# A change to a kernel

A Trainium2 kernel in raw Bass. Each change is traced through the code before it is run; then its result is given, and at the end why.

## The inputs

From the reference program:

~~~python
kernel_name = 'mk_xattn_seq_d2_seqx_r8_d16588'
_drawn_inputs = setup_inputs
def setup_inputs(seed: int=0):
    np.random.seed(seed)
    _w = jnp.asarray
    def _rec_inputs():
        import jax
        import jax.numpy as jnp
        _rk = jax.random.key(seed)
        x = -0.0002928 + 1 * jax.random.normal(jax.random.fold_in(_rk, 1), (8, 100, 128), jnp.float32)
        _lenS = 100 - jax.random.randint(jax.random.fold_in(_rk, 7), (8,), 0, max(1, 100 // 4) + 1, jnp.int32)
        _lenS2 = 1444 - jax.random.randint(jax.random.fold_in(_rk, 8), (8,), 0, max(1, 1444 // 4) + 1, jnp.int32)
        _ctx_1024P = jax.random.normal(jax.random.fold_in(_rk, 11), (8, 16, 128), jnp.float32)
        _ctx_1024c = jax.random.dirichlet(jax.random.fold_in(_rk, 511), 0.3 * jnp.ones((16,), jnp.float32), (8, 1444))
        _ctx_1024t = jnp.einsum('bsk,bkd->bsd', _ctx_1024c, _ctx_1024P)
        _ctx_1024t = _ctx_1024t * jax.lax.rsqrt(jnp.mean(jnp.square(_ctx_1024t)) + 1e-12) * 0.953939
        ctx_1024 = -1.39393e-06 + 0.999914 * (_ctx_1024t + 0.3 * jax.random.normal(jax.random.fold_in(_rk, 611), (8, 1444, 128), jnp.float32))
        return (x, ctx_1024)
    x, ctx_1024 = _rec_inputs()
    def _L0_xattn_setup():
        import jax, jax.numpy as jnp
        import numpy as np
        B, Q, KV = (2, 256, 256)
        D_MODEL = 128
        N_HEADS = 16
        D_KV = 64
        EPS = 1e-06
        key = jax.random.key(seed)
        ks = jax.random.split(key, 7)
        s = 0.02
        return {'hidden_states': jax.random.normal(ks[0], (B, Q, D_MODEL), jnp.float32), 'key_value_states': jax.random.normal(ks[1], (B, KV, D_MODEL), jnp.float32), 'wq': jax.random.normal(ks[2], (D_MODEL, N_HEADS * D_KV), jnp.float32) * s, 'wk': jax.random.normal(ks[3], (D_MODEL, N_HEADS * D_KV), jnp.float32) * s, 'wv': jax.random.normal(ks[4], (D_MODEL, N_HEADS * D_KV), jnp.float32) * s, 'wo': jax.random.normal(ks[5], (N_HEADS * D_KV, D_MODEL), jnp.float32) * s, 'norm_w': jnp.ones((D_MODEL,), jnp.float32)}
    _L0_xattn_all = _L0_xattn_setup()
    _L0_xattn_in = {k: v for k, v in _L0_xattn_all.items() if k in ('wq', 'wk', 'wv', 'wo', 'norm_w')}
    del _L0_xattn_all
    def _L1_xattn_setup():
        import jax, jax.numpy as jnp
        import numpy as np
        B, SR, SF, D = (8, 256, 256, 128)
        key = jax.random.key(seed)
        k1, k2 = jax.random.split(key)
        H_real = jax.random.normal(k1, (B, SR, D), dtype=jnp.float32)
        H_fake = jax.random.normal(k2, (B, SF, D), dtype=jnp.float32)
        return {'H_real': H_real, 'H_fake': H_fake}
    _L1_xattn_all = _L1_xattn_setup()
    _L1_xattn_in = {k: v for k, v in _L1_xattn_all.items() if k in ()}
    del _L1_xattn_all
    return {'x': x, 'ctx_1024': ctx_1024, 'L0_xattn_wq': _L0_xattn_in['wq'], 'L0_xattn_wk': _L0_xattn_in['wk'], 'L0_xattn_wv': _L0_xattn_in['wv'], 'L0_xattn_wo': _L0_xattn_in['wo'], 'L0_xattn_norm_w': _L0_xattn_in['norm_w']}
def setup_inputs(seed=0):
    import zlib
    import numpy as np
    out = dict(_drawn_inputs(seed))
    spreads = {'L0_xattn_norm_w': (1.0, 0.6)}
    factors = {'L0_xattn_wq': 2.854, 'L0_xattn_wk': 2.956}
    for name, (base, spread) in spreads.items():
        noise = np.random.default_rng([zlib.crc32(name.encode()), seed]).standard_normal(out[name].shape)
        drawn = base * np.exp(spread * noise) if base else spread * noise
        out[name] = jnp.asarray(drawn.astype(out[name].dtype))
    for name, factor in factors.items():
        out[name] = (out[name] * factor).astype(out[name].dtype)
    return out
~~~

## The kernel

This version passes the check below. Parts that the changes do not touch are left out, as marked.

~~~python
from contextlib import ExitStack
import concourse.bass as bass
from concourse import mybir
F32 = mybir.dt.float32
F32R = mybir.dt.float32r
ALU = mybir.AluOpType
ACT = mybir.ActivationFunctionType
AX = mybir.AxisListType
EPS = 1e-6
DH = 64
P = 128
QD = 32
def bass_two_cross_attentions(nc, x, ctx_in, wq, wk, wv, wo, norm_w, out):
    B, Q, D = x.shape
    S = ctx_in.shape[1]
    H = wq.shape[1] // DH
    HP = H // 2
    R = H * Q
    FULL = S // P
    TAIL = S - FULL * P
    TW = TAIL + 1
    MAIN = FULL * P
    SLOTS = FULL + 1
    RUN = SLOTS * QD
    assert D == P and 3 * TW <= P and R % 2 == 0 and B % 2 == 0 and R == 12 * P + 64 and Q > 96
    LATE = -1
    ITEMS = [0, 1, 2, 3, 4, 5, 6, 7, 8, 9, LATE, 12, 10, 11]
    STEPS = len(ITEMS)
    NG = STEPS // 2
    ODD = ITEMS.index(LATE) // 2
    CHUNKS = [(0, 512), (512, 512), (1024, S - 1024)]
    NC = len(CHUNKS)
    TURN_SLOTS = [(0, 4), (4, 4), (8, 3)]
    DMA_LAG, HI_LAG, LO_LAG, PV_LAG = 3, 5, 5, 7
    STASHED = [1, 3, 6]
    TOTAL = STEPS * B + 2 * ODD + PV_LAG + 2
    LAST_LATE = STEPS * B + ITEMS.index(LATE)
    def item_at(step):
        b, s = divmod(step, STEPS)
        if step < 0 or b > B:
            return None
        item = ITEMS[s]
        return item if (1 <= b if item == LATE else b < B) else None
    def rows(item):
        return Q if item == LATE else min(P, R - P * item)
    def quadrants(item):
        return 2 if rows(item) <= 2 * QD else 4
    UPTO = []
    for step in range(STEPS * (B + 1)):
        UPTO.append((UPTO[-1] if UPTO else 0) + (item_at(step) is not None))
    def upto(step):
        return 0 if step < 0 else UPTO[min(step, len(UPTO) - 1)]
    GROUPS = [(b, g) for b in range(B + 1) for g in range(NG)
              if item_at(STEPS * b + 2 * g) is not None or item_at(STEPS * b + 2 * g + 1) is not None]
    def group_at(step, lag):
        b, s = divmod(step - lag, STEPS)
        return ((b, s // 2) if (b, s // 2) in GROUPS else None), s % 2
    def number(group):
        return GROUPS.index(group)
    def tiles(group, piece):
        b, g = group
        there = [t for t in range(2) if item_at(STEPS * b + 2 * g + t) is not None
                 and quadrants(item_at(STEPS * b + 2 * g + t)) > 2 * piece]
        return (there[0], len(there)) if there else None
    PIECES = [(group, piece) for group in GROUPS for piece in range(2) if tiles(group, piece)]
    def pieces_to(group, piece=1):
        return len([k for k in PIECES if k <= (group, piece)])
    def moves(group, piece):
        if group[1] in STASHED:
            return 4 * piece
        return 8 if tiles(group, piece) else 0
    def landed_value(group, piece):
        same = [k for k in GROUPS if number(k) % 2 == number(group) % 2 and k <= group]
        return 16 * sum(moves(k, piece) for k in same)
    def stashes(group):
        return len([k for k in GROUPS if k[1] in STASHED and k <= group])
    UNITS = []
    for b, g in GROUPS:
        if g != ODD:
            UNITS.append(("pair", b, g))
        else:
            if b >= 1:
                UNITS.append(("late", b - 1, g))
            if b < B:
                UNITS.append(("last", b, g))
    def unit_no(unit):
        return UNITS.index(unit) + 1
    def last_unit_no(group):
        b, g = group
        if g != ODD:
            return unit_no(("pair", b, g))
        return unit_no(("last", b, g)) if b < B else unit_no(("late", b - 1, g))
    def product_at(step):
        group, half = group_at(step, PV_LAG)
        if group is None:
            return None
        b, g = group
        if g != ODD:
            return ("pair", b, g), half, 2
        unit = ("late", b - 1, g) if half == 0 else ("last", b, g)
        return (unit, 0, 1) if unit in UNITS else None
    def finished_at(step):
        had = product_at(step - 1)
        return had[0] if had is not None and had[1] == had[2] - 1 else None
    OUT_HEADS = {(4, "B"): range(0, 4), (5, "B"): range(4, 8), (6, "B"): range(8, 12), (7, "A"): range(12, 16)}
    OUT_STEP = 7
    ROW_STEP = 8
    FIN_STEP = 4
    CTX_STEPS = [11, 12, 13]
    ODD_PAIRS = {(2, "A"): 0, (3, "A"): 1, (8, "B"): 2, (9, "A"): 3, (10, "A"): 4, (10, "B"): 5}
    EVEN_PAIRS = {(0, "A"): 6, (1, "A"): 7}
    SPLIT_STEPS = [4, 5]
    SPLIT_SLOTS = [(0, 6), (6, 11)]
    LO_STEPS = [5, 6]
    CTX0_LO_STEPS = [1, 2]
    STACK_STEP = 4
    LOAD_STEP = 7
    STORE_STEP = 5
    def bank_uses(step, place):
        b, s = divmod(step, STEPS)
        if b == 0:
            if place == "A" and s < HP - 1:
                yield "pair", 0, s + 1
        elif b % 2 == 1:
            if (s, place) in ODD_PAIRS and b + 1 < B:
                yield "pair", b + 1, ODD_PAIRS[s, place]
        elif (s, place) in EVEN_PAIRS and b < B:
            yield "pair", b, EVEN_PAIRS[s, place]
        if (s, place) == (FIN_STEP, "A") and b >= 2:
            yield "final", b - 2, 0
        if (s, place) == (OUT_STEP, "A") and 1 <= b <= B:
            yield "out", b - 1, 0
        if (s, place) == (ROW_STEP, "A") and 1 <= b <= B:
            yield "rows", b - 1, 0
        if s in CTX_STEPS and place == "A" and b + 1 < B:
            yield "ctx", b + 1, CTX_STEPS.index(s)
    USES = [use for step in range(TOTAL) for place in "AB" for use in bank_uses(step, place)]
    def use_no(use):
        return USES.index(use) + 1
    HI_USES = [use for use in USES if use[0] in ("pair", "ctx")]
    def hi_no(use):
        return HI_USES.index(use) + 1
    def head_cols(h):
        at = (h % 2) * HP + h // 2
        return slice(P * at, P * (at + 1))
    stash = nc.dram_tensor("stashed_blocks", [2, P, 4, 2 * RUN], F32).ap()
    with ExitStack() as stack:
        def sb(name, shape, dt=F32):
            return stack.enter_context(nc.sbuf_tensor(name, shape, dt))
        def sem(name):
            return stack.enter_context(nc.semaphore(name))
        ident = sb("ident", [P, P])
        lo_rows = sb("lo_rows", [P, 1])
        hi_rows = sb("hi_rows", [P, 1])
        norm_col = sb("norm_col", [P, 1])
        x_T = sb("x_T", [P, B * Q])
        xn_T = sb("xn_T", [P, B * Q])
        wqk = sb("wqk", [P, H * D])
        wvo = sb("wvo", [P, H * D])
        q_hi = sb("q_hi", [P, 2, R], F32R)
        q_lo = sb("q_lo", [P, 2, R], F32R)
        ctx_raw = sb("ctx_raw", [P, SLOTS, D])
        c_hi = [sb(f"c_hi{i}", [P, SLOTS, D], F32R) for i in range(2)]
        c_lo = [sb(f"c_lo{i}", [P, FULL, D], F32R) for i in range(2)]
# ... lines 165 to 168 left out
        tails = [sb(f"tails{i}", [P, P]) for i in range(2)]
        neg_max = sb("neg_max", [P, STEPS])
        sums = sb("sums", [P, STEPS])
        late_rinv = sb("late_rinv", [P, 1])
        ones_rows = sb("ones_rows", [P, D])
# ... lines 174 to 181 left out
        result = sb("result", [P, D])
        blocks = sb("blocks", [P, 2, 4, 2, SLOTS, QD])
        with ExitStack() as early:
            def staged(name, shape):
                return early.enter_context(nc.sbuf_tensor(name, shape, F32))
# ... lines 187 to 197 left out
            wvT = staged("wvT", [P, HP * D])
        turned_p = sb("turned_p", [P, 5, 8, SLOTS, QD], F32R)
        LO_REGIONS = [0, 1, 3]
        HI_REGIONS = [2, 4]
        def lo_region(group):
            return LO_REGIONS[number(group) % 3]
        def hi_region(group):
            return HI_REGIONS[number(group) % 2]
        def ps(name, banks):
            return stack.enter_context(nc.psum_tensor(name, [P, banks, 512], F32))
# ... lines 208 to 210 left out
        WQK_BANKS = [(0, ps_s[:, 0]), (2, ps_s[:, 2]), (1, ps_o[:, 0]), (3, ps_s[:, 4])]
        PAIR0_BANK = ps_s[:, 0]
        CTX0_BANKS = [ps_s[:, 4], ps_s[:, 5], ps_s[:, 3]]
        WEIGHT_BANKS = [ps_s[:, 4], ps_s[:, 5]]
        WVT_STEPS = {1: 0, 2: 1}
        WVO_STEPS = {3: 0, 4: 1, 5: 2, 6: 3}
# ... lines 217 to 238 left out
        xT_copied = sem("xT_copied")
        xnT_copied = sem("xnT_copied")
        wvT_turned = sem("wvT_turned")
        wvT_copied = sem("wvT_copied")
        wvo_made = sem("wvo_made")
        wvo_ready = sem("wvo_ready")
        ctx0_turned = sem("ctx0_turned")
        ctx0_hi = sem("ctx0_hi")
        ctx0_lo = sem("ctx0_lo")
        pair0_made = sem("pair0_made")
        pair0_hi = sem("pair0_hi")
        pair0_lo = sem("pair0_lo")
        scored = sem("scored")
        maxed = sem("maxed")
        exped = sem("exped")
        tail_hi = sem("tail_hi")
        tail_split = sem("tail_split")
        block_turned = sem("block_turned")
        stashed = sem("stashed")
        landed = [[sem(f"landed{piece}_{i}") for i in range(2)] for piece in range(2)]
        rounded = sem("rounded")
        remainder = sem("remainder")
        product = sem("product")
        product_part = sem("product_part")
        product_out = sem("product_out")
        narrow_raw = sem("narrow_raw")
        ones_begun = sem("ones_begun")
        ones_ready = sem("ones_ready")
        inverted = sem("inverted")
        late_inverted = sem("late_inverted")
        bank_made = sem("bank_made")
        bank_hi = sem("bank_hi")
        bank_read = sem("bank_read")
        c_hi_done = sem("c_hi_done")
        c_lo_done = sem("c_lo_done")
        stack_steps = sem("stack_steps")
        tail_masked = sem("tail_masked")
# ... lines 276 to 279 left out
        def need(eng, semaphore, value):
            if value > 0:
                eng.wait_ge(semaphore, value)
        def of_pair(q, j):
            return q[:, :, 2 * Q * j:2 * Q * (j + 1)].rearrange("p a (h q) -> p h a q", h=2)
        def in_bank(bank):
            return bank[:, 0:4 * Q].rearrange("p (h a q) -> p h a q", h=2, a=2)
        def cT_main(cT, c):
            j0, nj = TURN_SLOTS[c]
            return cT[:, 0:MAIN].rearrange("p (b j i) -> p j b i", b=4, i=QD)[:, j0:j0 + nj]
        def ps_main(bank, c):
            return bank[:, 0:P * TURN_SLOTS[c][1]].rearrange("p (j b i) -> p j b i", b=4, i=QD)
        def cT_tail(cT):
            return cT[:, MAIN:S]
        def ps_tail(bank):
            return bank[:, P * TURN_SLOTS[NC - 1][1]:P * TURN_SLOTS[NC - 1][1] + TAIL]
        def score_tile(step, m):
            at = NC * (step % 2)
            return ps_s[0:m, at:at + NC, :].rearrange("p b n -> p (b n)")[:, 0:S]
        def move(group, a, k):
            t0, nt = tiles(group, a // 2)
            src = blocks[QD * a:QD * (a + 1), number(group) % 2, k, t0:t0 + nt, :, :]
            dst = turned_p[QD * k:QD * (k + 1), lo_region(group), 2 * a + t0:2 * a + t0 + nt, :, :]
            return dst.rearrange("p t s j -> p (t s j)").bitcast(F32), src.rearrange("p t s j -> p (t s j)")
        def of_piece(region, group, piece, n):
            t0, nt = tiles(group, piece)
            return turned_p[:, region].rearrange("p (a t) s j -> p a t (s j)", t=2)[
                :, 2 * piece:2 * piece + 2, t0:t0 + nt, 0:n]
        block = stack.enter_context(nc.Block())
        @block.sync
        def _(sp):
            def load_ctx(b):
                main = ctx_in[b:b + 1, 0:MAIN, :].rearrange("a (p j) d -> p (a j) d", j=FULL)
                sp.dma_start(ctx_raw[:, 0:FULL, :], main).then_inc(ctx_loaded, 16)
                for k in range(3):
                    sp.dma_start(ctx_raw[k * TW:k * TW + TAIL, FULL, :], ctx_in[b, MAIN:S, :])\
                        .then_inc(ctx_loaded, 16)
            sp.dma_start(x_rows[0:Q, :, :], x.rearrange("b q d -> q b d")).then_inc(x_loaded, 16)
            for i in range(2):
                half = slice(512 * i, 512 * (i + 1))
                sp.dma_start(wq_sb[:, half], wq[:, half]).then_inc(wq_loaded[i], 16)
                sp.dma_start(wk_sb[:, half], wk[:, half]).then_inc(wk_loaded[i], 16)
                if i == 0:
                    sp.dma_start(norm_col[:, :], norm_w.rearrange("(d a) -> d a", a=1)).then_inc(norm_loaded, 16)
                    sp.wait_ge(consts_begun, 1)
                    load_ctx(0)
            sp.dma_start(wv_sb[:, :], wv).then_inc(wvo_loaded, 16)
            sp.dma_start(wo_sb[:, :, :], wo.rearrange("(g e) d -> e g d", e=P)).then_inc(wvo_loaded, 16)
            def spread(group):
                b, g = group
                n = number(group)
                sp.wait_ge(block_turned, 2 * upto(STEPS * b + 2 * g + 1))
                if n >= 3:
                    sp.wait_ge(product, last_unit_no(GROUPS[n - 3]))
                elif n == 2:
                    sp.wait_ge(wvo_ready, 4)
                elif n == 0:
                    sp.wait_ge(wqk_ready, 4)
                    sp.wait_ge(xT_copied, 2)
                if g in STASHED:
                    put_away(group)
                    return
                for a in range(4):
                    for k in range(4):
                        if tiles(group, a // 2) is not None:
                            sp.dma_start(*move(group, a, k)).then_inc(landed[a // 2][n % 2], 16)
            def put_away(group):
                at = stashes(group)
                if at > 2:
                    had = [k for k in GROUPS if k[1] in STASHED][at - 3]
                    sp.wait_ge(landed[1][number(had) % 2], landed_value(had, 1))
                sp.dma_start(stash[at % 2].rearrange("p k n -> p (k n)"),
                             blocks[:, number(group) % 2, :, :, :, :].rearrange("p k t s j -> p (k t s j)"))\
                    .then_inc(stashed, 16)
            def bring_back(group):
                at = stashes(group)
                sp.wait_ge(stashed, 16 * at)
                for k in range(4):
                    src = stash[at % 2, :, k, :].rearrange("(a i) n -> i a n", a=4)
                    dst = turned_p[QD * k:QD * (k + 1), lo_region(group), :, :, :]
                    sp.dma_start(dst.rearrange("p (a t) s j -> p a (t s j)", t=2).bitcast(F32), src)\
                        .then_inc(landed[1][number(group) % 2], 16)
            for step in range(TOTAL):
                b, s = divmod(step, STEPS)
                group, half = group_at(step, DMA_LAG)
                if group is not None and half == 0:
                    spread(group)
                elif group is not None and group[1] in STASHED:
                    bring_back(group)
                if s == LOAD_STEP and b + 1 < B:
                    if b:
                        sp.wait_ge(bank_made, use_no(("ctx", b, NC - 1)))
                    else:
                        sp.wait_ge(ctx0_turned, NC)
                    sp.wait_ge(c_lo_done, 2 * (b + 1))
                    sp.wait_ge(stack_steps, 3 * (b + 1))
                    load_ctx(b + 1)
                if s == STORE_STEP and b >= 2:
                    sp.wait_ge(bank_read, use_no(("final", b - 2, 0)))
                    sp.dma_start(out[b - 2, :, :], result[0:Q, :]).then_inc(stored, 16)
            sp.wait_ge(bank_read, use_no(("final", B - 1, 0)))
            sp.dma_start(out[B - 1, :, :], result[0:Q, :]).then_inc(stored, 16)
            sp.wait_ge(stored, 16 * B)
        @block.gpsimd
        def _(pool):
            pool.memset(ident[:, :], 0.0).then_inc(ident_begun, 1)
            pool.wait_ge(ident_begun, 1)
# ... lines 387 to 411 left out
            def stack_tail(b):
                raw = ctx_raw[:, FULL, :]
                dst = c_hi[b % 2][:, FULL, :]
                pool.tensor_copy(tail_a[:, :].bitcast(F32R), raw).then_inc(stack_steps, 1)
                pool.wait_ge(stack_steps, 3 * b + 1)
                pool.tensor_tensor(dst, raw, tail_a[:, :], ALU.subtract).then_inc(stack_steps, 1)
                pool.wait_ge(stack_steps, 3 * b + 2)
                pool.tensor_scalar(tail_a[:, :], tail_a[:, :], hi_rows[:, 0:1], None, ALU.mult)\
                    .then_inc(tail_masked, 1)
                pool.tensor_scalar(dst, dst.bitcast(F32), lo_rows[:, 0:1], None, ALU.mult)\
                    .then_inc(tail_masked, 1)
                pool.wait_ge(tail_masked, 2 * (b + 1))
                pool.tensor_tensor(dst, tail_a[:, :], dst.bitcast(F32), ALU.add)\
                    .then_inc(stack_steps, 1)
            pool.wait_ge(ctx_loaded, 16 * 4)
            stack_tail(0)
            def split_tail(step):
                item = item_at(step)
                if item is None:
                    return
                m, k = rows(item), upto(step)
                t = tails[step % 2]
                src = probs[step % 2][0:m, MAIN:S + 1]
                pool.wait_ge(inverted, k)
                for c in range(2):
                    pool.tensor_copy(t[0:m, c * TW:(c + 1) * TW].bitcast(F32R), src).then_inc(tail_hi, 1)
                pool.wait_ge(tail_hi, 2 * k)
                pool.tensor_tensor(t[0:m, 2 * TW:3 * TW].bitcast(F32R), src, t[0:m, 0:TW],
                                   ALU.subtract).then_inc(tail_split, 1)
            def take_remainder(group, piece):
                if group is None or tiles(group, piece) is None:
                    return
                lo = of_piece(lo_region(group), group, piece, FULL * QD)
                hi = of_piece(hi_region(group), group, piece, FULL * QD)
                pool.wait_ge(rounded, pieces_to(group, piece))
                pool.tensor_tensor(lo, lo.bitcast(F32), hi.bitcast(F32), ALU.subtract).then_inc(remainder, 1)
            def ctx_lo(b, part):
                j0, j1 = SPLIT_SLOTS[part]
                pool.wait_ge(c_hi_done, 2 * b + part + 1)
                pool.tensor_tensor(c_lo[b % 2][:, j0:j1, :], ctx_raw[:, j0:j1, :],
                                   c_hi[b % 2][:, j0:j1, :].bitcast(F32), ALU.subtract).then_inc(c_lo_done, 1)
            for step in range(TOTAL):
# ... lines 454 to 459 left out
                take_remainder(*group_at(step, LO_LAG))
                if s == STACK_STEP and 1 <= b < B:
                    if b >= 2:
                        pool.wait_ge(product, unit_no(("late", b - 2, ODD)))
                    pool.wait_ge(ctx_loaded, 64 * (b + 1))
                    stack_tail(b)
                if s == ROW_STEP and 1 <= b < B:
                    pool.wait_ge(bank_read, use_no(("out", b - 1, 0)))
                    pool.tensor_copy(x1_hi[:, :], x1_T[:, :]).then_inc(x1_hi_done, 1)
# ... lines 469 to 472 left out
        def _(act):
            def copy_wqT(half):
                act.wait_ge(wT_turned, 2 * half + 1)
                act.activation(wqT[:, 512 * half:512 * (half + 1)], WEIGHT_BANKS[0], ACT.Copy).then_inc(wqT_copied, 1)
            def copy_wkT(half):
                act.wait_ge(wT_turned, 2 * half + 2)
                act.activation(wkT[:, 512 * half:512 * (half + 1)], WEIGHT_BANKS[1], ACT.Copy).then_inc(wkT_copied, 1)
            def copy_wqk(k):
                i, bank = WQK_BANKS[k]
                act.wait_ge(wqk_made, k + 1)
                act.activation(wqk[:, 512 * i:512 * (i + 1)], bank, ACT.Copy,
                               scale=norm_col[:, 0:1]).then_inc(wqk_ready, 1)
# ... lines 485 to 510 left out
            def round_bank(step, place):
                b, s = divmod(step, STEPS)
                for use in bank_uses(step, place):
                    what, bb, k = use
                    if what == "pair":
                        act.wait_ge(bank_made, use_no(use))
                        act.activation(of_pair(q_hi, k), in_bank(ps_m[:, 0]), ACT.Copy).then_inc(bank_hi, 1)
                    elif what == "ctx":
                        act.wait_ge(bank_made, use_no(use))
                        t = act.activation(cT_main(cT_hi[bb % 2], k), ps_main(ps_m[:, 0], k), ACT.Copy)
                        if k == NC - 1:
                            t = act.activation(cT_tail(cT_hi[bb % 2]), ps_tail(ps_m[:, 0]), ACT.Copy)
                        t.then_inc(bank_hi, 1)
            def exponential(step):
                item = item_at(step)
                if item is None:
                    return
                m, s = rows(item), step % STEPS
                act.wait_ge(maxed, upto(step))
                need(act, block_turned, 2 * upto(step - 2))
                act.activation(probs[step % 2][0:m, 0:S], score_tile(step, m), ACT.Exp,
                               bias=neg_max[0:m, s:s + 1],
                               accum_out=sums[0:m, s:s + 1]).then_inc(exped, 1)
            def round_piece(group, piece):
                if group is None or tiles(group, piece) is None:
                    return
                n = number(group)
                by = 1 if group[1] in STASHED else piece
                act.wait_ge(landed[by][n % 2], landed_value(group, by))
                if n >= 2:
                    act.wait_ge(product, last_unit_no(GROUPS[n - 2]))
                act.activation(of_piece(hi_region(group), group, piece, RUN),
                               of_piece(lo_region(group), group, piece, RUN).bitcast(F32), ACT.Copy)\
                    .then_inc(rounded, 1)
            def round_ctx(b, part):
                j0, j1 = SPLIT_SLOTS[part]
                act.activation(c_hi[b % 2][:, j0:j1, :], ctx_raw[:, j0:j1, :], ACT.Copy).then_inc(c_hi_done, 1)
            def copy_part(unit):
                first, w = {"pair": (2 * P, 2 * P), "late": (P, Q), "last": (2 * QD, 4 * QD)}[unit[0]]
                act.wait_ge(product, unit_no(unit))
                act.activation(o_part[:, 0:w], ps_o[:, 0, first:first + w], ACT.Copy).then_inc(product_part, 1)
            for step in range(TOTAL):
                b, s = divmod(step, STEPS)
                if step == 0:
                    copy_wqT(1)
                    copy_wkT(1)
                if s == OUT_STEP and b == B:
                    act.wait_ge(bank_read, use_no(("out", B - 1, 0)))
                    act.activation(x1_hi[:, :], x1_T[:, :], ACT.Copy).then_inc(x1_hi_done, 1)
                round_piece(*group_at(step, HI_LAG))
                round_bank(step, "A")
                exponential(step)
                unit = finished_at(step + 1)
                if unit is not None:
                    copy_part(unit)
                round_bank(step, "B")
                if step == 0:
                    copy_wqk(2)
                    copy_wqk(3)
                if step < 2:
                    round_ctx(0, step)
                if s in SPLIT_STEPS and 1 <= b < B:
                    if s == SPLIT_STEPS[0]:
                        act.wait_ge(ctx_loaded, 64 * (b + 1))
                        if b >= 2:
                            act.wait_ge(product, unit_no(("late", b - 2, ODD)))
                    round_ctx(b, SPLIT_STEPS.index(s))
                if step in WVT_STEPS:
                    i = WVT_STEPS[step]
                    act.wait_ge(wvT_turned, i + 1)
                    act.activation(wvT[:, 512 * i:512 * (i + 1)], ps_o[:, 0], ACT.Copy).then_inc(wvT_copied, 1)
                if step in WVO_STEPS:
                    i = WVO_STEPS[step]
                    act.wait_ge(wvo_made, i + 1)
                    act.activation(wvo[:, 512 * i:512 * (i + 1)], ps_o[:, 0], ACT.Copy).then_inc(wvo_ready, 1)
        @block.vector
        def _(dve):
# ... lines 588 to 610 left out
            for i in range(B):
                dve.tensor_scalar(xn_rows[0:Q, i, :], x_rows[0:Q, i, :], stats[0:Q, 5, i:i + 1], None,
                                  ALU.mult).then_inc(xn_ready, 1)
            def lo_part(dst, src, hi):
                return dve.tensor_tensor(dst, src, hi.bitcast(F32), ALU.subtract)
            for c in range(NC):
                dve.wait_ge(ctx0_hi, c + 1)
# ... lines 618 to 623 left out
            def read_bank(step, place):
                for use in bank_uses(step, place):
                    what, bb, k = use
                    if what == "pair":
                        dve.wait_ge(bank_hi, hi_no(use))
                        lo_part(of_pair(q_lo, k), in_bank(ps_m[:, 0]), of_pair(q_hi, k)).then_inc(bank_read, 1)
                    elif what == "ctx":
                        dve.wait_ge(bank_hi, hi_no(use))
                        hi, lo = cT_hi[bb % 2], cT_lo[bb % 2]
# ... lines 633 to 635 left out
                        t.then_inc(bank_read, 1)
                    elif what == "out":
                        dve.wait_ge(bank_made, use_no(use))
                        dve.wait_ge(xT_copied, 2)
                        dve.tensor_tensor(x1_T[:, :], ps_m[:, 0, 0:Q], x_T[:, bb * Q:(bb + 1) * Q],
                                          ALU.add).then_inc(bank_read, 1)
                        if bb == B - 1:
                            dve.wait_ge(x1_hi_done, B)
                            lo_part(x1_lo[:, :], x1_T[:, :], x1_hi[:, :]).then_inc(x1_split, 1)
                    elif what == "rows":
                        dve.wait_ge(bank_made, use_no(use))
                        dve.tensor_copy(x1_rows[0:Q, :], ps_m[0:Q, 0, 0:D]).then_inc(bank_read, 1)
                    elif what == "final":
                        dve.wait_ge(bank_made, use_no(use))
                        dve.wait_ge(late_inverted, bb + 1)
# ... lines 651 to 657 left out
            def take_out(unit):
                what, b, g = unit
                dve_count = unit_no(unit)
                if what == "late":
# ... lines 662 to 664 left out
                    return
                if g == 0 and b:
                    dve.wait_ge(bank_made, use_no(("out", b - 1, 0)))
                if what == "pair":
# ... lines 669 to 672 left out
                    dve.tensor_tensor(o_norm[:, r0:r0 + 2 * P].rearrange("p (t a j) -> p a t j", a=4, t=2), *a_by_t,
                                      ALU.mult).then_inc(o_normed, 1)
                else:
                    dve.wait_ge(product_part, dve_count)
                    w = 2 * QD
                    dve.tensor_tensor(o_part[:, 0:w], ps_o[:, 0, 0:w], o_part[:, 0:w], ALU.add)\
                        .then_inc(narrow_raw, 1)
                    dve.wait_ge(narrow_raw, b + 1)
                    dve.tensor_tensor(o_norm[:, R - w:R], o_part[:, 0:w], o_part[:, w:2 * w],
                                      ALU.mult).then_inc(o_normed, 1)
            def maximum(step):
                item = item_at(step)
                if item is None:
                    return
                m, s = rows(item), step % STEPS
                dve.wait_ge(scored, upto(step))
                dve.tensor_reduce(neg_max[0:m, s:s + 1], score_tile(step, m), AX.X, ALU.max,
                                  negate=True).then_inc(maxed, 1)
            def turn_blocks(step):
                item = item_at(step)
                if item is None:
                    return
                b, s = divmod(step, STEPS)
                group, t = (b, s // 2), s % 2
                n = number(group)
                m = QD * quadrants(item)
                dst = blocks[0:m, n % 2, :, t, :, :].rearrange("p k s j -> p k (s j)")
                if n >= 2 and GROUPS[n - 2][1] in STASHED:
                    dve.wait_ge(stashed, 16 * stashes(GROUPS[n - 2]))
                elif n >= 2:
                    for piece in range(2):
                        if tiles(GROUPS[n - 2], piece) is not None:
                            dve.wait_ge(landed[piece][n % 2], landed_value(GROUPS[n - 2], piece))
                dve.wait_ge(exped, upto(step))
                dve.transpose(dst[:, :, 0:FULL * QD],
                              probs[step % 2][0:m, 0:MAIN].rearrange("p (k n) -> p k n", k=4))\
                    .then_inc(block_turned, 1)
                dve.wait_ge(tail_split, upto(step))
                dve.transpose(dst[:, :, FULL * QD:RUN], tails[step % 2][0:m, :].rearrange("p (k n) -> p k n", k=4))\
                    .then_inc(block_turned, 1)
            def invert(step):
                item = item_at(step)
                if item is None:
                    return
                m, s = rows(item), step % STEPS
                dve.wait_ge(exped, upto(step))
                dve.reciprocal(probs[step % 2][0:m, S:S + 1], sums[0:m, s:s + 1]).then_inc(inverted, 1)
                if item == LATE:
                    dve.reciprocal(late_rinv[0:m, :], sums[0:m, s:s + 1]).then_inc(late_inverted, 1)
            for step in range(TOTAL):
                b, s = divmod(step, STEPS)
                if step:
                    invert(step - 1)
# ... lines 726 to 729 left out
                unit = finished_at(step + 1)
                if unit is not None:
                    take_out(unit)
                read_bank(step, "B")
        @block.tensor
        def _(pe):
            pe.wait_ge(ident_ready, 1)
            def turn_weights(half):
                for i, (src, loaded) in enumerate(((wq_sb, wq_loaded), (wk_sb, wk_loaded))):
                    pe.wait_ge(loaded[half], 16)
                    if half == 1:
                        pe.wait_ge(ctx0_lo, i + 1)
                    for j in range(4):
                        g = 4 * half + j
                        t = pe.transpose(WEIGHT_BANKS[i][:, P * j:P * (j + 1)], src[:, P * g:P * (g + 1)], ident[:, :])
                    t.then_inc(wT_turned, 1)
            def make_wqk(k):
                i, bank = WQK_BANKS[k]
                pe.wait_ge(wqT_copied, i % 2 + 1)
                pe.wait_ge(wkT_copied, i % 2 + 1)
                for j in range(4):
                    h = 2 * (4 * (i % 2) + j) + i // 2
                    at = slice(DH * (h % 2), DH * (h % 2) + DH)
                    blk = slice(P * (h // 2), P * (h // 2) + P)
                    t = pe.matmul(bank[:, P * j:P * (j + 1)], wqT[at, blk], wkT[at, blk],
                                  start=True, stop=True)
                t.then_inc(wqk_made, 1)
            def turn_x(src, half, done):
                for j in range(4):
                    t = pe.transpose((ps_o, ps_m)[half][:, 0, Q * j:Q * (j + 1)], src[0:Q, 4 * half + j, :],
                                     ident[0:Q, 0:Q])
                t.then_inc(done, 1)
            def make_pair(even, j, bank):
                for i in range(2):
                    t = pe.matmul(bank[:, 2 * Q * i:2 * Q * (i + 1)], wqk[:, head_cols(2 * j + i)],
                                  xn_T[:, Q * even:Q * (even + 2)], start=True, stop=True)
                return t
            turn_weights(0)
            for half in range(2):
                make_wqk(half)
                pe.wait_ge(xn_ready, 4 * (half + 1))
                turn_x(xn_rows, half, xn_turned)
            def turn_ctx(dst, c):
                j0, nj = TURN_SLOTS[c]
                for j in range(j0, j0 + nj):
                    t = pe.transpose(dst[:, P * (j - j0):P * (j - j0 + 1)], ctx_raw[:, j, :], ident[:, :])
                if c == NC - 1:
                    t = pe.transpose(ps_tail(dst), ctx_raw[0:TAIL, FULL, :], ident[0:TAIL, 0:TAIL])
                return t
# ... lines 779 to 784 left out
            for half in range(2):
                pe.wait_ge(xnT_copied, half + 1)
                turn_x(x_rows, half, x_turned)
            def scores(step):
# ... lines 789 to 819 left out
            def bank_free(use):
                need(pe, bank_read, use_no(use) - 1)
            def write_bank(step, place):
                b, s = divmod(step, STEPS)
                for use in bank_uses(step, place):
# ... lines 825 to 838 left out
                    elif what == "final":
                        bank_free(use)
                        pe.wait_ge(product_out, unit_no(("late", bb, ODD)) - normed_before(("late", bb, ODD)))
                        pe.transpose(ps_m[0:Q, 0, 0:D], late_T[:, :], ident[:, :]).then_inc(bank_made, 1)
                heads = OUT_HEADS.get((s, place))
                if heads and 1 <= b <= B:
                    use = ("out", b - 1, 0)
                    if heads[0] == 0:
                        bank_free(use)
                    pe.wait_ge(o_normed, NG * b if heads[-1] == H - 1 else NG * (b - 1) + NG - 2)
                    for h in heads:
                        t = pe.matmul(ps_m[:, 0, 0:Q], wvo[:, head_cols(h)], o_norm[:, Q * h:Q * (h + 1)],
# ... lines 851 to 853 left out
            def normed_before(unit):
                return len([u for u in UNITS[:unit_no(unit)] if u[0] != "late"])
            def out_waits(unit):
                i = UNITS.index(unit)
                if i == 0:
                    pe.wait_ge(wvo_ready, 4)
                    pe.wait_ge(ones_ready, 1)
                    return
                had = UNITS[i - 1]
                if had[0] == "late":
                    pe.wait_ge(product_out, unit_no(had) - normed_before(had))
                else:
                    pe.wait_ge(o_normed, normed_before(had))
            def products(step):
                had = product_at(step)
# ... lines 869 to 906 left out
                if part == parts - 1:
                    t.then_inc(product, 1)
            for step in range(TOTAL):
                scores(step)
# ... lines 911 to 930 left out
                if step in WVO_STEPS:
# ... lines 932 to 934 left out
                    else:
                        pe.wait_ge(wvo_ready, i)
                    for j in range(4):
                        h = 2 * (4 * (i % 2) + j) + i // 2
# ... lines 939 to 942 left out
_INS = ['x', 'ctx_1024', 'L0_xattn_wq', 'L0_xattn_wk', 'L0_xattn_wv', 'L0_xattn_wo', 'L0_xattn_norm_w']
_OUTS = [((8, 100, 128), 'float32')]
def kernel(**inputs):
# ... lines 946 to 951 left out
    for name in _INS:
        a = _np.ascontiguousarray(inputs[name])
        arrays[f"in_{name}_dram"] = a
        args.append(nc.dram_tensor(f"in_{name}_dram", a.shape, _mybir.dt.from_np(a.dtype), kind="ExternalInput").ap())
    for i, (shape, dtype) in enumerate(_OUTS):
        dt = _mybir.dt.from_np(_np.dtype(dtype))
        args.append(nc.dram_tensor(f"out_{i}_dram", shape, dt, kind="ExternalOutput").ap())
# ... lines 959 to 962 left out
~~~

## The check

Each version is built for the chip and then run in the instruction-level simulator with its race detector on. The run must end, and the outputs must be finite and agree with the reference within bounds. A version can fail by a data race, a semaphore race, a deadlock, NaN or inf, wrong values, a read of memory that it has not written, or a refusal by the build. The simulator fills memory that was never written with NaN and refuses most reads of bytes that still belong to an earlier tile. The race detector takes semaphore waits and drains, with what follows from them, as order. Queue order serves between TensorE's matmuls and transposes, except in the row-tile case below; on another engine it does not order a compute instruction's write after an earlier compute instruction's read, whatever the distance. It also counts as data races, when nothing orders them, two engines on one PSUM bank and 32-partition quadrant, reads included; two matmuls from different row tiles of one tiling mode into one bank and quadrant; and two Pool instructions in which different Q7 cores both read or both write the same 16 partitions, the cores being counted from each operand's start partition. A wait on an engine's compute instruction covers its earlier compute instructions. Most reads of SBUF or PSUM bytes last written under another tensor's name are refused, padding included.

## Change 1, to the kernel above

~~~diff
--- before.py
+++ after.py
@@ -32,8 +32,8 @@
     NC = len(CHUNKS)
     TURN_SLOTS = [(0, 4), (4, 4), (8, 3)]
     DMA_LAG, HI_LAG, LO_LAG, PV_LAG = 3, 5, 5, 7
-    STASHED = [1, 3, 6]
-    TOTAL = STEPS * B + 2 * ODD + PV_LAG + 2
+    ACT_MOVES = [(3, 2), (3, 3)]
+    TOTAL = STEPS * B + 2 * ODD + PV_LAG + 3
     LAST_LATE = STEPS * B + ITEMS.index(LATE)
     def item_at(step):
         b, s = divmod(step, STEPS)
@@ -65,15 +65,9 @@
     PIECES = [(group, piece) for group in GROUPS for piece in range(2) if tiles(group, piece)]
     def pieces_to(group, piece=1):
         return len([k for k in PIECES if k <= (group, piece)])
-    def moves(group, piece):
-        if group[1] in STASHED:
-            return 4 * piece
-        return 8 if tiles(group, piece) else 0
     def landed_value(group, piece):
-        same = [k for k in GROUPS if number(k) % 2 == number(group) % 2 and k <= group]
-        return 16 * sum(moves(k, piece) for k in same)
-    def stashes(group):
-        return len([k for k in GROUPS if k[1] in STASHED and k <= group])
+        same = [k for k in GROUPS if number(k) % 2 == number(group) % 2 and k <= group and tiles(k, piece)]
+        return 16 * 8 * len(same)
     UNITS = []
     for b, g in GROUPS:
         if g != ODD:
@@ -105,7 +99,7 @@
     OUT_HEADS = {(4, "B"): range(0, 4), (5, "B"): range(4, 8), (6, "B"): range(8, 12), (7, "A"): range(12, 16)}
     OUT_STEP = 7
     ROW_STEP = 8
-    FIN_STEP = 4
+    FIN_STEP = 5
     CTX_STEPS = [11, 12, 13]
     ODD_PAIRS = {(2, "A"): 0, (3, "A"): 1, (8, "B"): 2, (9, "A"): 3, (10, "A"): 4, (10, "B"): 5}
     EVEN_PAIRS = {(0, "A"): 6, (1, "A"): 7}
@@ -115,7 +109,7 @@
     CTX0_LO_STEPS = [1, 2]
     STACK_STEP = 4
     LOAD_STEP = 7
-    STORE_STEP = 5
+    STORE_STEP = 6
     def bank_uses(step, place):
         b, s = divmod(step, STEPS)
         if b == 0:
@@ -143,7 +137,6 @@
     def head_cols(h):
         at = (h % 2) * HP + h // 2
         return slice(P * at, P * (at + 1))
-    stash = nc.dram_tensor("stashed_blocks", [2, P, 4, 2 * RUN], F32).ap()
     with ExitStack() as stack:
         def sb(name, shape, dt=F32):
             return stack.enter_context(nc.sbuf_tensor(name, shape, dt))
@@ -254,7 +247,6 @@
         tail_hi = sem("tail_hi")
         tail_split = sem("tail_split")
         block_turned = sem("block_turned")
-        stashed = sem("stashed")
         landed = [[sem(f"landed{piece}_{i}") for i in range(2)] for piece in range(2)]
         rounded = sem("rounded")
         remainder = sem("remainder")
@@ -336,36 +328,15 @@
                 elif n == 0:
                     sp.wait_ge(wqk_ready, 4)
                     sp.wait_ge(xT_copied, 2)
-                if g in STASHED:
-                    put_away(group)
-                    return
                 for a in range(4):
                     for k in range(4):
-                        if tiles(group, a // 2) is not None:
+                        if tiles(group, a // 2) is not None and (a, k) not in ACT_MOVES:
                             sp.dma_start(*move(group, a, k)).then_inc(landed[a // 2][n % 2], 16)
-            def put_away(group):
-                at = stashes(group)
-                if at > 2:
-                    had = [k for k in GROUPS if k[1] in STASHED][at - 3]
-                    sp.wait_ge(landed[1][number(had) % 2], landed_value(had, 1))
-                sp.dma_start(stash[at % 2].rearrange("p k n -> p (k n)"),
-                             blocks[:, number(group) % 2, :, :, :, :].rearrange("p k t s j -> p (k t s j)"))\
-                    .then_inc(stashed, 16)
-            def bring_back(group):
-                at = stashes(group)
-                sp.wait_ge(stashed, 16 * at)
-                for k in range(4):
-                    src = stash[at % 2, :, k, :].rearrange("(a i) n -> i a n", a=4)
-                    dst = turned_p[QD * k:QD * (k + 1), lo_region(group), :, :, :]
-                    sp.dma_start(dst.rearrange("p (a t) s j -> p a (t s j)", t=2).bitcast(F32), src)\
-                        .then_inc(landed[1][number(group) % 2], 16)
             for step in range(TOTAL):
                 b, s = divmod(step, STEPS)
                 group, half = group_at(step, DMA_LAG)
                 if group is not None and half == 0:
                     spread(group)
-                elif group is not None and group[1] in STASHED:
-                    bring_back(group)
                 if s == LOAD_STEP and b + 1 < B:
                     if b:
                         sp.wait_ge(bank_made, use_no(("ctx", b, NC - 1)))
@@ -531,12 +502,23 @@
                 act.activation(probs[step % 2][0:m, 0:S], score_tile(step, m), ACT.Exp,
                                bias=neg_max[0:m, s:s + 1],
                                accum_out=sums[0:m, s:s + 1]).then_inc(exped, 1)
+            def spread_one(group, half):
+                if group is None or tiles(group, 1) is None:
+                    return
+                b, g = group
+                n = number(group)
+                if half == 0:
+                    act.wait_ge(block_turned, 2 * upto(STEPS * b + 2 * g + 1))
+                    if n >= 3:
+                        act.wait_ge(product, last_unit_no(GROUPS[n - 3]))
+                    elif n == 2:
+                        act.wait_ge(wvo_ready, 4)
+                act.dma_start(*move(group, *ACT_MOVES[half])).then_inc(landed[1][n % 2], 16)
             def round_piece(group, piece):
                 if group is None or tiles(group, piece) is None:
                     return
                 n = number(group)
-                by = 1 if group[1] in STASHED else piece
-                act.wait_ge(landed[by][n % 2], landed_value(group, by))
+                act.wait_ge(landed[piece][n % 2], landed_value(group, piece))
                 if n >= 2:
                     act.wait_ge(product, last_unit_no(GROUPS[n - 2]))
                 act.activation(of_piece(hi_region(group), group, piece, RUN),
@@ -559,6 +541,7 @@
                     act.activation(x1_hi[:, :], x1_T[:, :], ACT.Copy).then_inc(x1_hi_done, 1)
                 round_piece(*group_at(step, HI_LAG))
                 round_bank(step, "A")
+                spread_one(*group_at(step, DMA_LAG))
                 exponential(step)
                 unit = finished_at(step + 1)
                 if unit is not None:
@@ -697,9 +680,7 @@
                 n = number(group)
                 m = QD * quadrants(item)
                 dst = blocks[0:m, n % 2, :, t, :, :].rearrange("p k s j -> p k (s j)")
-                if n >= 2 and GROUPS[n - 2][1] in STASHED:
-                    dve.wait_ge(stashed, 16 * stashes(GROUPS[n - 2]))
-                elif n >= 2:
+                if n >= 2:
                     for piece in range(2):
                         if tiles(GROUPS[n - 2], piece) is not None:
                             dve.wait_ge(landed[piece][n % 2], landed_value(GROUPS[n - 2], piece))
~~~

### Trace

1. The diff in order.
 - `STASHED` goes, `ACT_MOVES = [(3, 2), (3, 3)]` arrives, and `TOTAL` grows by one.
 - `moves` and `stashes` go. `landed_value` becomes 128 per same-parity group that has the piece.
 - `FIN_STEP` goes from 4 to 5, which moves the "final" use of the bank `ps_m[:, 0]`. `STORE_STEP` goes from 5 to 6.
 - The DRAM tensor `stash` and the semaphore `stashed` go, with `put_away` and `bring_back`. SP now skips the two moves of `ACT_MOVES`.
 - `spread_one` on the ScalarE queue issues those two moves, one per half, between `round_bank(step, "A")` and `exponential(step)`.
 - `round_piece` waits on `landed[piece]` for every group. `turn_blocks` waits on both pieces of group n-2.

2. Shapes: S=1444, FULL=11, RUN=384, STEPS=14, NG=7 and ODD=5, with groups numbered 0 to 56. A piece has two values of `a` and four of `k`, so 8 moves of 16, or 128. Piece 1 has `a` in {2, 3}: SP issues 6 and ScalarE issues 2, so 128 again. For (0, 5) only item 12 exists, with 64 rows and 2 quadrants, so piece 1 is None. SP, ScalarE and `landed_value` all skip it. The counts agree.

3. Can increments of group n+2 fill a `landed` wait meant for group n? Both issuers first wait for `block_turned` of group n+2. Its transposes come after `dve.wait_ge(landed[piece][n % 2], landed_value(GROUPS[n - 2], piece))`. For group 7, group 5 has no piece 1, but group 5's own transposes already waited for group 3's piece 1. The values stay separated.

4. Does ScalarE have enough order before it writes region 0, 1 or 3 over the early staging?
 - For n=0, at step 3, it waits `block_turned` 4. That follows `scored`, so the earlier x transposes on TensorE have finished, and the earlier VectorE work as well.
 - ScalarE itself waited `wqk_made` 4 in `copy_wqk(3)` at step 0, so the `wqT` and `wkT` reads are done.
 - For n=2, `act.wait_ge(wvo_ready, 4)` is present.
 - Group 1's old write also followed `block_turned` 8, through `stashed`, and the new one waits for 8 directly.
 - The exact staging layout is left out, but the printed waits cover the same users.

5. Could the new ScalarE wait block the pipeline? For group n with first step s0, half 0 runs at s0+3 and waits for transposes up to s0+1. `exponential(s0+3)` already needs those. The product of group n-3 finishes at TensorE step s0-6+8 = s0+2, and `copy_part` on ScalarE at s0+2 waits for it already. Half 1 is issued at s0+4 and its landing is waited for by `round_piece` at s0+6. The transpose at s0+4 waits for `exped` of s0+4, which ScalarE issues after the move. No cycle comes from this part.

6. Is the ScalarE DMA legal? A plain float32 copy between SBUF regions with no cast is allowed on HWDGE; the Trainium skill's page on DMA: Bandwidth & Descriptors ties casts, not plain copies, to GpSimd. Source and destination take their partitions from dim 0 over 32 partitions.

7. Next, `FIN_STEP = 5`. The uses of the single bank `ps_m[:, 0]` are counted in `USES`, and `bank_free(use)` waits for `bank_read >= use_no(use) - 1`. The "out" accumulation begins before its listed place: `OUT_HEADS` has `(4, "B"): range(0, 4)`, while `bank_uses` yields "out" at `(7, "A")`. Does moving "final" from (4, "A") to (5, "A") put it inside that open span?

8. Numbers for `USES`:
 - b=0: seven pairs at s=0..6 and three ctx, total 10.
 - b=1: pairs at (2,A) and (3,A), "out" at (7,A), "rows" at (8,A), pairs at (8,B), (9,A), (10,A) and (10,B), then three ctx. That is 11, total 21.
 - b=2: pairs at (0,A) and (1,A) are 22 and 23, `("final", 0, 0)` at (5,A) is 24, and `("out", 1, 0)` at (7,A) is 25.

9. TensorE at step 32, place B (b=2, s=4), has heads 0 to 3. It runs `if heads[0] == 0: bank_free(use)` with `use = ("out", 1, 0)`, so it waits for `bank_read >= 24`. The 24th increment belongs to "final". VectorE gives it only after `dve.wait_ge(bank_made, use_no(use))`, that is `bank_made >= 24`. TensorE makes that increment in `pe.transpose(ps_m[0:Q, 0, 0:D], late_T[:, :], ident[:, :]).then_inc(bank_made, 1)`, issued at step 33, place A, behind the blocked wait in the same queue.

10. Can anything else raise `bank_read` to 24? The printed increments are one per use; the extra split for the last batch increments `x1_split`. Parts of `read_bank` and `write_bank` are left out, but the three statements of step 9 are printed. Before the change "final" sat at (4, "A"), ahead of (4, "B"), so number 24 had been made before the wait on it.

11. Does the cycle exist earlier? At b=1, (4,B), "out" for batch 0 is use 13 and needs 12. Uses 11 and 12 are the pairs at (2,A) and (3,A), already made, so this passes. The first blocked place is step 32, and it does not depend on timing.

12. The remaining places. SP at s=6 waits for "final" to be read before the store, which matches a read at s=5 but is never satisfied here. The extra step in `TOTAL` leaves room for the shifted tail: `item_at` returns None past the end, so helpers return early.

13. Weighing: the moves to ScalarE, the landed counts and the removed stash hold up on the printed lines. The shifted "final" makes TensorE wait at (4, "B") of b=2 for the read of a bank result that TensorE itself writes only at (5, "A"). TensorE and VectorE are then expected to stop on every schedule, before any output can be judged. The forecast is a deadlock.

Verdict before the run: it deadlocks (chance of passing: 3 in 100).

### Result

The version deadlocked.

~~~text
DeadlockException: Deadlock detected!
simulate(): machine quiescent with 18 timeline(s) still parked — deadlock:
  core 0 I-1325: parked on SemWait { wait: SyncWait { sync_type: semaphore, id: 154, ant_name: Some("inverted"), wait_mode: sem_ge_imm, wait_value: Some(33), wait_reg: None }, receive_overhead_ns: 35 }
  core 0 I-2356: parked on SemWait { wait: SyncWait { sync_type: semaphore, id: 137, ant_name: Some("maxed"), wait_mode: sem_ge_imm, wait_value: Some(33), wait_reg: None }, receive_overhead_ns: 4 }
  core 0 I-330: parked on SemWait { wait: SyncWait { sync_type: semaphore, id: 158, ant_name: Some("bank_read"), wait_mode: sem_ge_imm, wait_value: Some(24), wait_reg: None }, receive_overhead_ns: 0 }
[cut]
~~~

## Trying a fix

Steps 8 to 10 found it. TensorE's wait at step 32, place B, is for `bank_read` 24. `maxed` 33 and `inverted` 33 belong to step 33 and starve behind it. `FIN_STEP = 5` set it off. A repair can open "out" after "final"; moving the `OUT_HEADS` places keeps the later "final".

~~~diff
--- before.py
+++ after.py
@@ -97,5 +97,5 @@
         had = product_at(step - 1)
         return had[0] if had is not None and had[1] == had[2] - 1 else None
-    OUT_HEADS = {(4, "B"): range(0, 4), (5, "B"): range(4, 8), (6, "B"): range(8, 12), (7, "A"): range(12, 16)}
+    OUT_HEADS = {(5, "B"): range(0, 4), (6, "A"): range(4, 8), (6, "B"): range(8, 12), (7, "A"): range(12, 16)}
     OUT_STEP = 7
     ROW_STEP = 8
~~~

At (5, "A") TensorE now writes "final" before (5, "B") waits for its read. Heads keep their order and close at (7, "A"); no other use falls between. The last "final" is at step 131, inside a `TOTAL` of 132. The new risk is low: the left-out order of the helpers at (6, "A"), and a race in the ScalarE moves that the deadlock hid. The printed waits cover those moves, so a pass is expected. Chance of passing: 88 in 100.

The patched version passed the check.

The run confirms that TensorE no longer waits on itself and that the moved heads still give right values; it was not run on a chip. The patch cures the fault and gives up the start of "out" one step earlier. Setting `FIN_STEP` back to 4 would also put "final" before the opening of "out". That the printed `bank_read` 24 line is TensorE's wait is not certain: the line names no engine, and SP waits for 24 at step 34. "The printed waits cover those moves" passes over the left-out staging layout.

## Why change 1 failed

The code gives the deciding rule: an in-order queue cannot pass a wait that needs its own later instruction. Before the change, "final" at (4, "A") came before the opening of "out" at (4, "B"), and only that order protected the wait. A chip would hang too; the Trainium skill's page Debugging Trainium Hangs lists an unsatisfiable set of semaphore waits as a usual cause of a kernel hang (not run).

The trace in hindsight. The forecast was right. Step 9 decided it, on the counts of step 8, and both hold.

Steps 9 and 10 rested partly on left-out lines: the calls of `write_bank` in the TensorE loop and parts of `write_bank` and `read_bank` are not printed. The deadlock bears out that nothing else brings `bank_read` to 24. Step 4 rested on the unprinted staging layout. The patched version keeps `ACT_MOVES`, `spread_one` and the new `landed_value`, so in the simulator the doubts of steps 3 to 6 are settled for those lines; on a chip they are not run.

To carry over. When a use of a shared PSUM bank is moved in a schedule whose waits are numbered by listed place, check where each neighbouring use issues its first write, not only where it is listed: an accumulation that opens early waits for every lower-numbered use.
